# A change to a kernel

A Trainium2 kernel in raw Bass. Each change is traced through the code before it is run; then its result is given, and at the end why.

## The inputs

The reference program's inputs, by name, type and shape:

~~~text
x: float32 [4, 256, 48, 48]
L0_conv_w1: float32 [128, 256, 7, 7]
L0_conv_b1: float32 [128]
L0_conv_w2: float32 [49, 128, 1, 1]
L0_conv_b2: float32 [49]
L0_conv_bn_gamma: float32 [49]
L0_conv_bn_beta: float32 [49]
L0_conv_bn_mean: float32 [49]
L0_conv_bn_var: float32 [49]
L0_ffn_Wr: float32 [256, 8]
L0_ffn_br: float32 [8]
L0_ffn_W1: float32 [8, 256, 512]
L0_ffn_b1: float32 [8, 512]
L0_ffn_W2: float32 [8, 512, 256]
L0_ffn_b2: float32 [8, 256]
L0_ffn_gamma: float32 [256]
L0_ffn_beta: float32 [256]
~~~

## The kernel

This version passes the check below. Parts that the changes do not touch are left out, as marked.

~~~python
from contextlib import ExitStack
import concourse.bass as bass
from concourse import mybir
from concourse.bass import ds
ALU = mybir.AluOpType
ACT = mybir.ActivationFunctionType
F32 = mybir.dt.float32
F32R = mybir.dt.float32r
F16 = mybir.dt.float16
U32 = mybir.dt.uint32
AX = mybir.AxisListType
P = 128
B, C, HH, WW = 4, 256, 48, 48
KS = 7
ROWS = [3, 0, 1, 2, 4, 5, 6]
TAPS = KS * KS
SIDE = HH // 2
IMGS = B * 4
PIX = SIDE * SIDE
N = IMGS * PIX
SB = N // B
CC = C // P
CMID = 128
TR = 4
TT = TR * SIDE
NT = SIDE // TR
BI = IMGS // B
MO = 6
TILES = SIDE // MO
# ... lines 30 to 35 left out
V_TURNS = CC * NT // 2
OG = 16
# ... lines 38 to 45 left out
BN_STEPS = 5
SIG_STEPS = 7
class Steps:
    def __init__(self, eng, sem, run, per, first=0):
        self.eng, self.sem, self.base, self.n = eng, sem, run * per, first
    def did(self, ins):
        self.n += 1
        ins.then_inc(self.sem, 1)
    def settle(self):
        after(self.eng, self.sem, self.base + self.n)
    def at(self, n):
        assert self.n == n, (self.n, n)
# ... lines 58 to 74 left out
def toom_tables():
    import numpy as np
    data, taps, back = np.zeros((NP, NP)), np.zeros((NP, KS)), np.zeros(NP)
    for k in range(NP):
# ... lines 79 to 81 left out
        if k < NP - 1:
            norm = np.prod([POINTS[k] - p for p in roots])
            taps[k] = [POINTS[k] ** j for j in range(KS)]
        else:
            norm = 1.0
            taps[k, KS - 1] = 1.0
# ... lines 88 to 93 left out
def data_table():
    import numpy as np
    data = toom_tables()[0]
    t = np.zeros((TR, SIDE, NP, TR, TILES), np.float32)
    for tile in range(TILES):
        for q in range(NP):
            w = MO * tile + q - KS // 2
            if 0 <= w < SIDE:
                for row in range(TR):
                    t[row, w, :, row, tile] = data[:, q]
    return t.reshape(TT, VCOLS)
def tap_table():
    import numpy as np
    taps = toom_tables()[1]
    t = np.zeros((OG, KS, NP, OG), np.float32)
    for o in range(OG):
        t[o, :, :, o] = taps.T
    return t.reshape(OG * KS, NP * OG)
def conv_phase(nc, xt, w1g, b1, w2, b2, bn_gamma, bn_beta, bn_mean, bn_var, ident_d, data_d, tap_d, xn_d, attn_d):
    PIECES = CC * KS
    OGS = CMID // OG
# ... lines 115 to 121 stand in the diff
    with ExitStack() as ctx:
        def sb(name, shape, dt):
            return ctx.enter_context(nc.sbuf_tensor(name, shape, dt))
        def ps(name, shape):
            return ctx.enter_context(nc.psum_tensor(name, shape, F32))
        def sem(name):
            return ctx.enter_context(nc.semaphore(name))
        U = sb("U", [P, 2, NP, PIECES, CMID], F16)
        V = sb("V", [P, 2, 2, NP, CC, BI, ROWT], F16)
        xa = sb("xa", [TT, XBUFS, NT, C], F32)
        work = sb("work", [P, 15 * BW], F32)
        E = sb("E", [TT, BI, NT * TAPS + EPAD - TAPS], F32)
        spare = sb("spare", [1, 1], F32)
        ident = sb("ident", [P, P], F32)
        Td = sb("Td", [TT, VCOLS], F32)
        Gt = sb("Gt", [OG * KS, NP * OG], F32)
        st = sb("st", [TT, 2, NT, 6], F32)
        mv = sb("mv", [TT, 2, NT, 2], F32)
        ve = sb("ve", [TT, 2, NT], F32)
# ... lines 141 to 146 left out
        w2s = sb("w2s", [TAPS, CMID], F32)
        w2T = sb("w2T", [CMID, TAPS], F32)
        bnp = sb("bnp", [TAPS, 8], F32)
        brow = sb("brow", [1, NT, TAPS], F32)
        ones = sb("ones", [P, P], F32)
        b1s = sb("b1s", [CMID, 1], F32)
        mags = sb("mags", [OG * KS, OGS], F32)
        sg = sb("sg", [P, PAIRS_OG, 4], F32)
        dg = sb("dg", [OG * KS, 2, OG * KS], F32)
# ... lines 156 to 159 left out
        aTs = work[0:TAPS, 12 * BW:15 * BW].bitcast(F16).rearrange("p (i a n) -> p i a n", i=2, a=2)
        pM = ps("pM", [P, 3, 512])
        pV = ps("pV", [P, 2, 512])
        pL = ps("pL", [P, 512])
        pA = ps("pA", [P, 2, 512])
        par_loaded = sem("par_loaded")
# ... lines 166 to 172 left out
        bound_ready = sem("bound_ready")
        sig_step = sem("sig_step")
# ... lines 175 to 177 left out
        bn_step = sem("bn_step")
        bn_rstd = sem("bn_rstd")
        w2_turned = sem("w2_turned")
        w2_ready = sem("w2_ready")
# ... lines 182 to 200 left out
        wst = ([V[:, 1].rearrange("p b k c i n -> p (b k c i n)").bitcast(F32)[
                   0:OG * KS, g * KS * C:(g + 1) * KS * C] for g in range(W_IN_V)]
               + [work[0:OG * KS, g * KS * C:(g + 1) * KS * C] for g in range(OGS - W_IN_V)])
        Gs = work[0:OG * KS, (OGS - W_IN_V) * KS * C:15 * BW].rearrange("p (a n) -> p a n", a=2)
        spots = U[:, :, :, :, CMID - 2 * OG:CMID].bitcast(F32).rearrange("p a k z n -> p (a k z) n")
        def u_out(a, u):
            pair, piece = u // U_PAIR, 2 * (u % U_PAIR)
            return U[:, a, :, piece:piece + 2, 2 * pair * OG:2 * (pair + 1) * OG].rearrange("p k z n -> p z k n")
        def u_in(u):
            banks = pA if u % 2 else pM[:, 0:2]
            return banks[:, :, 0:BW].rearrange("p z (k n) -> p z k n", n=2 * OG)
        def v_place(m):
            n, j = m // V_TURNS, m % V_TURNS
            return n, j // (V_TURNS // CC), j % (V_TURNS // CC)
# ... lines 215 to 223 left out
        def l_bank(b, i):
            return (pL, pV[:, 0, :], pV[:, 1, :], pM[:, 0, :])[i] if b == B - 1 else pL
        def a_bank(b, i, h):
            return pM[:, 1 + h, :] if b == B - 1 and i % 2 else pA[:, h, :]
        def load_w(eng, g):
            eng.dma_start(wst[g], w1g[g * OG * KS:(g + 1) * OG * KS, :]).then_inc(w_loaded[g], 16)
        block = ctx.enter_context(nc.Block())
        @block.sync
        def _(sp):
            def load_x(n):
                s = n % XBUFS
                if n >= XBUFS:
                    sp.wait_ge(v_turned, V_TURNS * (n - XBUFS + 1))
# ... lines 237 to 251 left out
            sp.dma_start(ident[:, :], ident_d).then_inc(id_loaded, 16)
# ... lines 253 to 257 left out
            sp.dma_start(w2s[:, :], w2).then_inc(par_loaded, 16)
            for k, v in enumerate((b2, bn_gamma, bn_beta, bn_mean, bn_var)):
                sp.dma_start(bnp[:, k:k + 1], v).then_inc(par_loaded, 16)
            sp.dma_start(b1s[:, :], b1).then_inc(par_loaded, 16)
# ... lines 262 to 280 left out
        def _(pool):
            nc.gpsimd.memset(mhalf[:, :], -0.5).then_inc(set_up, 1)
            nc.gpsimd.memset(ones[:, :], 1.0).then_inc(set_up, 1)
            nc.gpsimd.memset(E[:, :, NT * TAPS:], 0.0).then_inc(set_up, 1)
            pool.wait_ge(set_up, POOL_SET)
            def rsqrt(n):
# ... lines 287 to 291 left out
                nc.gpsimd.tensor_tensor(shift[:, n % 2], nmean[:, n % 2], rstd[:, n % 2],
                                        ALU.mult).then_inc(rstd_step, 1)
# ... lines 294 to 296 left out
            pool.wait_ge(bn_step, 1)
            nc.gpsimd.tensor_tensor(bnp[:, 6:7], bnp[:, 5:6], mhalf[0:TAPS, 0:1], ALU.pow).then_inc(bn_rstd, 1)
# ... lines 299 to 301 left out
        def _(act):
            def normalise_x(n):
                act.wait_ge(rstd_step, 2 * (n + 1))
                for t in range(NT):
                    last = nc.scalar.activation(xa[:, n % XBUFS, t, :], xa[:, n % XBUFS, t, :], ACT.Identity,
                                                bias=shift[:, n % 2, t:t + 1], scale=rstd[:, n % 2, t:t + 1])
                last.then_inc(xn_ready, 1)
            def magnitude(g):
                act.wait_ge(w_loaded[g], 16)
                if g > 0:
                    act.wait_ge(mag_ready, g)
                nc.scalar.activation(spots[0:OG * KS, 0:KS * C // OG, :], wst[g].rearrange("p (r n) -> p r n", n=OG), ACT.Abs,
                                     accum_out=mags[:, g:g + 1]).then_inc(mag_ready, 1)
            def v_high(m):
                b = m // (BI * V_TURNS)
                act.wait_ge(v_turned, m + 1)
                if b >= 2:
                    act.wait_ge(m_ready, NP * (b - 1))
                nc.scalar.copy(v_out(0, m), v_in(m)).then_inc(vhi_ready, 1)
            def u_high(u):
                act.wait_ge(u_turned, u + 1)
                nc.scalar.copy(u_out(0, u), u_in(u)).then_inc(uhi_ready, 1)
            def copy_m(b, p):
                act.wait_ge(m_ready, NP * b + 2 * p + 1)
                if p >= 2:
                    act.wait_ge(y_step, y_pair(b, p - 2))
                elif b > 0:
                    act.wait_ge(y_step, y_pair(b - 1, (4, 3)[p]))
                nc.scalar.activation(msb[:, p % 2, :], pM[:, (NP * b + 2 * p) % 3, 0:BW], ACT.Copy,
                                     scale=BACK[2 * p]).then_inc(m_copied, 1)
            def relu(b, i):
                act.wait_ge(y_step, (b + 1) * Y_STEPS)
                k = ydata[:, i * PIX:(i + 1) * PIX]
                nc.scalar.activation(k, k, ACT.Relu, bias=b1s[:, 0:1], scale=back_w[:, 0:1]).then_inc(k1_ready, 1)
            def exp(b, i):
                act.wait_ge(sm_step, shifted(b, i))
                nc.scalar.activation(E[:, i, 0:NT * TAPS], E[:, i, 0:NT * TAPS], ACT.Exp).then_inc(exp_ready, 1)
            def a_high(b, i):
                n = BI * b + i
                if n >= 2:
                    act.wait_ge(at_stored[n % 2], 16 * (n // 2))
                for h in range(2):
# ... lines 344 to 379 stand in the diff
                    if b < B - 1:
                        v_high(m)
                    if b > 0 and k == 0:
                        for i in range(BI):
                            relu(b - 1, i)
                    if k % 2 == 1 and k // 2 < PAIRS:
                        copy_m(b, k // 2)
                    if LN_SLOT.get(k - 1) is not None and BI * (b + 1) + LN_SLOT[k - 1] < IMGS:
                        normalise_x(BI * (b + 1) + LN_SLOT[k - 1])
                    if b < B - 1:
                        v_high(m + 1)
                    if b > 0 and 1 <= k <= BI:
                        exp(b - 1, k - 1)
                    if b > 0 and 4 <= k < 4 + BI:
                        a_high(b - 1, k - 4)
            for i in range(BI):
                relu(B - 1, i)
            for i in range(BI):
# ... lines 398 to 401 left out
        def _(dve):
            tt, stt = nc.vector.tensor_tensor, nc.vector.scalar_tensor_tensor
            Et = E[:, :, 0:NT * TAPS].rearrange("p i (t k) -> p i t k", k=TAPS)
            def ln(n):
                i = n % 2
                s = Steps(dve, ln_step, n, LN_STEPS)
                dve.wait_ge(x_loaded[n % XBUFS], 16 * (n // XBUFS + 1))
                for t in range(NT):
                    s.did(nc.vector.bn_stats(st[:, i, t, :], xa[:, n % XBUFS, t, :]))
                s.settle()
                carry(nc, spare[0:1, 0:1])
                for t in range(NT):
                    s.did(nc.vector.bn_aggr(mv[:, i, t, :], st[:, i, t, :]))
                s.settle()
                after(dve, rstd_step, 2 * n - 2)
                s.did(nc.vector.tensor_scalar(ve[:, i, :], mv[:, i, :, 1], 1e-6, None, ALU.add))
                s.did(nc.vector.tensor_scalar(nmean[:, i, :], mv[:, i, :, 0], -1.0, None, ALU.mult))
                s.at(LN_STEPS)
            def v_low(m):
                dve.wait_ge(vhi_ready, m + 1)
                tt(v_out(1, m), v_in(m), v_out(0, m), ALU.subtract).then_inc(vlo_ready, 1)
            def u_low(u):
                dve.wait_ge(uhi_ready, u + 1)
                tt(u_out(1, u), u_in(u), u_out(0, u), ALU.subtract).then_inc(u_ready, 1)
            def tap_scale(pair):
                if pair == 0:
                    dve.wait_ge(id_loaded, 16)
                for a in range(2):
                    dve.wait_ge(mag_ready, 2 * pair + a + 1)
                    nc.vector.tensor_scalar(dg[:, a, :], ident[0:OG * KS, 0:OG * KS], mags[:, 2 * pair + a:2 * pair + a + 1], None,
                                            ALU.mult).then_inc(mags_spread, 1)
                s = Steps(dve, sig_step, pair, SIG_STEPS)
                t, mine = sg[:, pair], slice(2 * pair * OG, 2 * (pair + 1) * OG)
                dve.wait_ge(bound_ready, pair + 1)
                s.did(nc.vector.tensor_reduce(t[:, 0:1], pL[:, 2 * P:2 * P + 2 * OG * KS], AX.X, ALU.max))
                s.settle()
                s.did(nc.vector.tensor_scalar(t[:, 0:1], t[:, 0:1], 2.0 ** -100, 2.0 ** 100, ALU.max, ALU.min))
                s.settle()
                s.did(nc.vector.tensor_scalar(t[:, 1:2].bitcast(U32), t[:, 0:1].bitcast(U32), 0x7F800000, None,
                                              ALU.bitwise_and))
                s.settle()
                s.did(nc.vector.tensor_scalar(t[:, 2:3], t[:, 1:2], 2.0 ** -TAP_BITS, None, ALU.mult))
                s.settle()
                s.did(nc.vector.reciprocal(t[:, 3:4], t[:, 2:3]))
                s.settle()
                if pair == 0:
                    dve.wait_ge(tap_loaded, 16)
                if pair >= 2:
                    dve.wait_ge(u_turned, U_PAIR * (pair - 1))
                s.did(nc.vector.tensor_scalar(Gs[:, pair % 2, :], Gt[:, :], t[0:OG * KS, 3:4], None, ALU.mult))
                s.did(nc.vector.tensor_copy(back_w[mine, :], t[mine, 2:3]))
                s.at(SIG_STEPS)
            y = [ydata.rearrange("p (r o t) -> p o r t", o=MO, t=TILES)[:, o] for o in range(MO)]
            def tiles_of(a):
                return a.rearrange("p (r t) -> p r t", t=TILES)
            def y_points(b, p):
                s = Steps(dve, y_step, b, Y_STEPS, 0 if p == 0 else 8 * p - 6)
                dve.wait_ge(m_copied, PAIRS * b + p + 1)
                dve.wait_ge(m_ready, NP * b + 2 * p + 2)
                m, a = pM[:, (NP * b + 2 * p + 1) % 3, 0:BW], POINTS[2 * p]
                s.did(stt(sd[:, p % 2, 0, :], m, BACK[2 * p + 1], msb[:, p % 2, :], ALU.mult, ALU.add))
                s.did(stt(sd[:, p % 2, 1, :], m, -BACK[2 * p + 1], msb[:, p % 2, :], ALU.mult, ALU.add))
                if p == 0:
                    return
                s.settle()
                if p == 1:
                    after(dve, logits_ready, BI * b)
                    for o in range(MO):
                        s.did(stt(y[o], tiles_of(sd[:, 1, o % 2, :]), a ** o, tiles_of(sd[:, 0, o % 2, :]),
                                  ALU.mult, ALU.add))
                else:
                    for o in range(MO):
                        s.did(stt(y[o], tiles_of(sd[:, p % 2, o % 2, :]), a ** o, y[o], ALU.mult, ALU.add))
            def y_end(b, which):
                s = Steps(dve, y_step, b, Y_STEPS, Y_STEPS - 2 + which)
                s.settle()
                k, o = ((NP - 2, 0), (NP - 1, MO - 1))[which]
                dve.wait_ge(m_ready, NP * b + k + 1)
                m = tiles_of(pM[:, (NP * b + k) % 3, 0:BW])
                s.did(stt(y[o], m, BACK[k], y[o], ALU.mult, ALU.add))
            def shift_logits(b, i):
                s = Steps(dve, sm_step, b, SM_STEPS, SHIFTED[i] - 3)
                L = l_bank(b, i)[0:TT, 0:NT * TAPS].rearrange("p (t k) -> p t k", t=NT)
                dve.wait_ge(logits_ready, BI * b + i + 1)
                s.did(nc.vector.tensor_reduce(mx[:, i, :], L, AX.X, ALU.max))
                s.settle()
                s.did(nc.vector.tensor_scalar(mx[:, i, :], mx[:, i, :], 0.0, None, ALU.max))
                s.settle()
                after(dve, aT_ready, 2 * (BI * (b - 1) + i + 1))
                s.did(stt(Et[:, i], L, 0.0, mx[:, i, :, None].broadcast_to([TT, NT, TAPS]),
                          ALU.max, ALU.subtract))
                s.at(SHIFTED[i])
            def normalise(b, i):
                s = Steps(dve, sm_step, b, SM_STEPS, NORMED[i] - 4)
                dve.wait_ge(exp_ready, BI * b + i + 1)
                s.did(nc.vector.tensor_reduce(sm[:, i, :], Et[:, i], AX.X, ALU.add))
                s.settle()
                s.did(nc.vector.reciprocal(sm[:, i, :], sm[:, i, :]))
                s.settle()
                s.did(nc.vector.tensor_scalar(sm[:, i, :], sm[:, i, :], ATT_SCALE, None, ALU.mult))
                s.settle()
                s.did(tt(Et[:, i], Et[:, i], sm[:, i, :, None].broadcast_to([TT, NT, TAPS]), ALU.mult))
                s.at(NORMED[i])
            def a_low(b, i):
                n = BI * b + i
                for h in range(2):
                    dve.wait_ge(ahi_ready, 2 * n + h + 1)
# ... lines 509 to 549 stand in the diff
                    if b < B - 1:
                        v_low(m)
                    if k == 0 and b > 0:
                        y_end(b - 1, 1)
                    if k % 2 == 0 and k > 0:
                        y_points(b, k // 2 - 1)
                    if k == NP - 1:
                        y_end(b, 0)
                    if b > 0 and 1 <= k <= BI:
                        shift_logits(b - 1, k - 1)
                    if b > 0 and 2 <= k < 2 + BI:
                        normalise(b - 1, k - 2)
                    if LN_SLOT.get(k) is not None and BI * (b + 1) + LN_SLOT[k] < IMGS:
                        ln(BI * (b + 1) + LN_SLOT[k])
                    if b < B - 1:
                        v_low(m + 1)
                    if b > 0 and 4 <= k < 4 + BI:
                        a_low(b - 1, k - 4)
            y_end(B - 1, 1)
# ... lines 569 to 578 left out
        def _(pe):
            def turn_v(m):
                n, c, g = v_place(m)
                if m % V_TURNS == 0:
                    pe.wait_ge(xn_ready, n + 1)
                if m >= 2:
                    pe.wait_ge(vlo_ready, m - 1)
                for r in range(2):
                    last = nc.tensor.matmul(v_in(m)[:, :, r * TR * TILES:(r + 1) * TR * TILES],
                                            xa[:, n % XBUFS, 2 * g + r, c * P:(c + 1) * P], Td[:, :],
                                            start=True, stop=True)
                last.then_inc(v_turned, 1)
            def turn_u(u):
                pair = u // U_PAIR
                if u % U_PAIR == 0:
                    pe.wait_ge(sig_step, SIG_STEPS * (pair + 1))
                if u >= 2:
                    pe.wait_ge(u_ready, u - 1)
                for z in range(2):
                    piece = 2 * (u % U_PAIR) + z
                    c, row = piece // KS, ROWS[piece % KS]
                    for a in range(2):
                        last = nc.tensor.matmul(u_in(u)[:, z, :, a * OG:(a + 1) * OG],
                                                wst[2 * pair + a][:, row * C + c * P:row * C + (c + 1) * P],
                                                Gs[:, pair % 2, :], start=True, stop=True)
                last.then_inc(u_turned, 1)
            def bound(pair):
                pe.wait_ge(mags_spread, 2 * (pair + 1))
                nc.tensor.matmul(pL[:, 2 * P:2 * P + 2 * OG * KS], ones[0:OG * KS, :], dg[:, :, :].rearrange("p a n -> p (a n)"),
                                 start=True, stop=True).then_inc(bound_ready, 1)
            def product(b, k, piece, hi_u, hi_v, start, stop):
                c, d = piece // KS, ROWS[piece % KS] - KS // 2
                first, end = TILES * max(0, -d), TILES * min(SIDE, SIDE - d)
                out = pM[:, (NP * b + k) % 3, 0:BW].rearrange("p (i n) -> p i n", i=BI)
                return nc.tensor.matmul(out[:, :, first:end], U[:, hi_u, k, piece, :],
                                        V[:, b % 2, hi_v, k, c, :, first + TILES * d:end + TILES * d],
                                        start=start, stop=stop)
            def conv(b, k, c):
                g = NP * b + k
                if c == 0:
                    if k == 0:
                        pe.wait_ge(vlo_ready, V_TURNS * BI * (b + 1))
                    if g >= 3:
                        pb, pk = (g - 3) // NP, (g - 3) % NP
                        if pk == NP - 1:
                            pe.wait_ge(y_step, (pb + 1) * Y_STEPS)
                        elif pk == NP - 2:
                            pe.wait_ge(y_step, (pb + 1) * Y_STEPS - 1)
                        elif pk % 2:
                            pe.wait_ge(y_step, y_pair(pb, pk // 2))
                        else:
                            pe.wait_ge(m_copied, PAIRS * pb + pk // 2 + 1)
                for piece in range(c * KS, (c + 1) * KS):
# ... lines 632 to 636 left out
            def logits(b, i):
# ... lines 638 to 641 left out
                    pe.wait_ge(sm_step, shifted(b, i - 1))
                L = l_bank(b, i)[0:TT, 0:NT * TAPS]
                nc.tensor.matmul(L, ones[0:1, 0:TT], brow[:, :, :].rearrange("p t k -> p (t k)"),
                                 start=True, stop=False)
                for t in range(NT):
                    at = i * PIX + t * TT
                    last = nc.tensor.matmul(L[:, t * TAPS:(t + 1) * TAPS], ydata[:, at:at + TT], w2T[:, :],
                                            start=False, stop=(t == NT - 1))
                last.then_inc(logits_ready, 1)
            def turn_a(b, i):
                n = BI * b + i
                pe.wait_ge(sm_step, b * SM_STEPS + NORMED[i])
                if b == B - 1 and i > 1:
                    pe.wait_ge(alo_ready, 2 * (n - 1))
                elif n > 0:
                    pe.wait_ge(alo_ready, 2 * n if b < B - 1 or i == 0 else 2 * (n - i))
                for h in range(2):
                    for t in range(3):
                        at = (3 * h + t) * TAPS
# ... lines 661 to 691 stand in the diff
                for k in range(NP):
                    for c in range(CC):
                        if b < B - 1:
                            turn_v(V_TURNS * BI * (b + 1) + 2 * k + c)
                        conv(b, k, c)
                    if b > 0 and k < BI:
                        logits(b - 1, k)
                    if b > 0 and 3 <= k < 3 + BI:
                        turn_a(b - 1, k - 3)
            for i in range(BI):
                logits(B - 1, i)
            for i in range(BI):
                turn_a(B - 1, i)
BLK = 3
R = KS // 2
EDGE = [w for w in range(SIDE) if w < R or w >= SIDE - R]
G0 = TT + SIDE * (TR - 1 - R - 1) + (SIDE - 1 - R)
GW = G0 + SIDE * (R - 1) + R + TT + TT
HHS = [(d, h) for d in (-1, 0, 1) for h in range(TR) if (d, h) not in ((-1, TR - 1), (1, 0))]
# ... lines 711 to 713 left out
SLOT = 4
# ... lines 715 to 718 left out
def spread_table():
    import numpy as np
    g = np.zeros((TAPS, len(EDGE) + 1, GW), np.float16)
    for v, w in enumerate([SIDE // 2] + EDGE):
        for ki in range(KS):
            for kj in range(KS):
                if 0 <= w + kj - R < SIDE:
                    g[ki * KS + kj, v, SIDE * ki + kj + G0] = 1
    return g
def attend_phase(nc, xt, xn_d, attn_d, spread_d, t_d, tn_d, mean, const_loads):
    with ExitStack() as ctx:
# ... lines 730 to 734 left out
        aT = sb("aT", [TAPS, 2, GI * PIX], F16)
# ... lines 736 to 738 left out
        X = sb("X", [TT, 2, NT, 2, C], F16)
# ... lines 740 to 742 left out
        ones = sb("ones2", [TT, 1], F32)
# ... lines 744 to 774 left out
        SUM_COLS = SLOT * 2 * BT
        LATE = 2
        SUMS = B + LATE
# ... lines 778 to 813 left out
        def _(pool):
# ... lines 815 to 817 left out
            nc.gpsimd.memset(ones[:, :], 1.0).then_inc(a_zeroed, 1)
            pool.wait_ge(a_zeroed, 4)
            def scale(n):
# ... lines 821 to 825 left out
                nc.gpsimd.tensor_tensor(shift[:, n % 2], nmean[:, :], rstd[:, n % 2],
                                        ALU.mult).then_inc(rstd_step, 1)
            def accumulate(n):
# ... lines 829 to 831 left out
                first = tn[:, (n - 1) % 2] if n % BI == 1 else a
                nc.gpsimd.tensor_tensor(a, first, tn[:, n % 2], ALU.add).then_inc(acc_step, 1)
# ... lines 834 to 837 left out
        def spread_out(eng, copy, g, parity, done, between):
# ... lines 839 to 842 left out
            for u in range(parity, NU, 2):
# ... lines 844 to 847 left out
                at = h * SIDE + k * SLOT
                copy(A[:, d + 1, :, at:at + SLOT],
                     pS[0:TT, u % SBANKS, 0:SLOT * 2 * BT].rearrange("p (w n) -> p n w", w=SLOT)).then_inc(done, 1)
        @block.scalar
        def _(act):
            act.dma_start(G[:, :, :], spread_d).then_inc(g_loaded, 16)
            def x_high(n):
# ... lines 855 to 857 left out
                nc.scalar.copy(X[:, n % 2, :, 0, :], xn[:, n % 2]).then_inc(xhi_ready, 1)
# ... lines 859 to 875 left out
            for n in range(IMGS):
                if n % GI == 0:
                    spread_out(act, nc.scalar.copy, n // GI, 0, a_by_act, x_high)
# ... lines 879 to 887 left out
        def _(dve):
            def x_low(n):
                dve.wait_ge(xhi_ready, n + 1)
                nc.vector.tensor_tensor(X[:, n % 2, :, 1, :], xn[:, n % 2], X[:, n % 2, :, 0, :],
                                        ALU.subtract).then_inc(xlo_ready, 1)
            def sums(n):
                s = Steps(dve, t_step, n, T_STEPS)
# ... lines 895 to 898 left out
                for u in range(3):
                    dve.wait_ge(o_ready, 3 * n + u + 1)
                    s.did(nc.vector.scalar_tensor_tensor(
                        ts_[:, n % 2, 2 * u:2 * u + 2, :].rearrange("p t c -> p (t c)"),
                        pO[0:TT, (3 * n + u) % OBANKS, :], 1.0 / ATT_SCALE,
                        xr[:, n % 2, 2 * u:2 * u + 2, :].rearrange("p t c -> p (t c)"), ALU.mult, ALU.add))
                s.at(T_SUMS)
            def statistics(n):
                s = Steps(dve, t_step, n, T_STEPS, T_SUMS)
                s.settle()
                for t in range(NT):
                    s.did(nc.vector.bn_stats(st[:, t, :], ts_[:, n % 2, t, :]))
                s.settle()
                for t in range(NT):
                    s.did(nc.vector.bn_aggr(mv[:, t, :], st[:, t, :]))
                s.settle()
                after(dve, rstd_step, 2 * n)
                s.did(nc.vector.tensor_scalar(ve[:, :], mv[:, :, 1], 1e-5, None, ALU.add))
                s.did(nc.vector.tensor_scalar(nmean[:, :], mv[:, :, 0], -1.0, None, ALU.mult))
                s.at(T_STEPS)
# ... lines 919 to 933 left out
            nc.vector.tensor_scalar(means, total[:, :, 0:B], 1.0 / SB, None, ALU.mult).then_inc(mean_ready, 1)
            for e in range(LATE):
                dve.wait_ge(mean_ready, e + 1)
                nc.vector.scalar_tensor_tensor(means[:, :, B - 1:B], total[:, :, B + e:B + e + 1], 1.0 / SB,
                                               means[:, :, B - 1:B], ALU.mult, ALU.add).then_inc(mean_ready, 1)
            dve.wait_ge(mean_ready, LATE + 1)
        @block.tensor
        def _(pe):
            pe.wait_ge(g_loaded, 16)
            def spread_taps(g):
                pe.wait_ge(at_loaded, 16 * (g + 1))
                a = aT[:, :, :].rearrange("p a (n i) -> p (a n) i", i=TT)
                for u, (d, h, k) in enumerate(ITEMS):
                    after(pe, a_by_dve if u % 2 else a_by_act, (NU * g + u - SBANKS) // 2 + 1)
                    for w in range(k * SLOT, (k + 1) * SLOT):
                        at = TT * d - SIDE * (h - R) - (w - R) + G0
                        v = 1 + EDGE.index(w) if w in EDGE else 0
                        o = (w % SLOT) * 2 * BT
                        last = nc.tensor.matmul(pS[0:TT, u % SBANKS, o:o + 2 * BT],
                                                G[:, v, at:at + TT], a[:, :, h * SIDE + w % MO * TILES + w // MO],
# ... lines 954 to 957 left out
            def attend(n):
                pe.wait_ge(xlo_ready, n + 1)
                for u in range(3):
# ... lines 961 to 963 left out
                    for t in (2 * u, 2 * u + 1):
                        terms = [(d, a, x) for d in (-1, 0, 1) if 0 <= t + d < NT
                                 for a, x in ((0, 0), (0, 1), (1, 0))]
                        for k, (d, a, x) in enumerate(terms):
                            last = nc.tensor.matmul(
                                pO[0:TT, (3 * n + u) % OBANKS, (t % 2) * C:(t % 2 + 1) * C],
                                A[:, d + 1, a * BT + (n % GI) * NT + t, :], X[:, n % 2, t + d, x, :],
                                start=(k == 0), stop=(k == len(terms) - 1))
                    last.then_inc(o_ready, 1)
            def sum_tokens(e, c):
                at = SUM_COLS + c * SUMS + e
                for t in range(NT):
                    tokens = acc[:, e, t] if e < B else tn[:, (IMGS - LATE + e - B) % 2, t]
                    last = nc.tensor.matmul(pS[:, 0, at:at + 1], tokens[:, c * P:(c + 1) * P],
                                            ones[:, :], start=(t == 0), stop=(t == NT - 1))
# ... lines 979 to 1004 left out
def ffn_phase(nc, mean, consts, t_d, tn_d, ew1, eb1, ew2, eb2, out):
    ident, wrs, brs, gam, bet = consts
    with ExitStack() as ctx:
# ... lines 1008 to 1011 left out
        ones = sb("ones3", [P, P], F32)
# ... lines 1013 to 1077 left out
        def _(sp):
# ... lines 1079 to 1091 left out
            def load_experts(b):
# ... lines 1093 to 1100 left out
                for k, e in enumerate(chosen):
                    sp.dma_start(b1r[:, k], ew_b(eb1, e)).then_inc(b_loaded, 16)
                    sp.dma_start(b2r[:, k], eb2[ds(e, 1), :].broadcast_to([P, C])).then_inc(b_loaded, 16)
# ... lines 1104 to 1126 left out
        def _(pool):
            nc.gpsimd.memset(ones[:, :], 1.0).then_inc(c_set, 1)
            nc.gpsimd.memset(mhalf[:, :], -0.5).then_inc(c_set, 1)
            pool.wait_ge(c_set, 2)
            def add_bias(b, m):
# ... lines 1132 to 1138 left out
                nc.gpsimd.tensor_tensor(tnb[:, s], tnk[:, s], b2c[:, 1:2, :].broadcast_to([P, CT, C]),
                                        ALU.add).then_inc(bias_added, 1)
                nc.gpsimd.tensor_tensor(tb[:, s], tk[:, s], bet[:, None, :].broadcast_to([P, CT, C]),
                                        ALU.add).then_inc(bias_added, 1)
# ... lines 1143 to 1154 left out
        def _(act):
# ... lines 1156 to 1161 left out
            def split_w1(b):
                if not is_first(b):
                    act.wait_ge(h_ready, JB * CHUNKS * b)
                for k in range(TOPK):
                    act.wait_ge(w1_loaded[k], 16 * (b + 1))
                    nc.scalar.copy(w1h[:, k], w1r[:, k]).then_inc(w1hi_ready, 1)
# ... lines 1168 to 1174 left out
            def take_x(b, m):
# ... lines 1176 to 1179 left out
                nc.scalar.copy(xh[:, s], pT[:, :, 0:CN]).then_inc(xh_ready, 1)
# ... lines 1181 to 1213 left out
        def _(dve):
            tt, stt = nc.vector.tensor_tensor, nc.vector.scalar_tensor_tensor
            s = Steps(dve, r_step, 0, R_STEPS)
            def do(ins):
                s.did(ins)
                s.settle()
            def softmax_shift(src, dst, col):
                do(nc.vector.tensor_reduce(rc[:, col:col + 1], src, AX.X, ALU.max))
                do(nc.vector.tensor_scalar(dst, src, rc[:, col:col + 1], None, ALU.subtract))
            def softmax_divide(src, dst, col):
                do(nc.vector.tensor_reduce(rc[:, col:col + 1], src, AX.X, ALU.add))
                do(nc.vector.reciprocal(rc[:, col:col + 1], rc[:, col:col + 1]))
                do(nc.vector.tensor_scalar(dst, src, rc[:, col:col + 1], None, ALU.mult))
# ... lines 1227 to 1231 left out
            do(nc.vector.tensor_scalar(r[:, 5, :], pT[0:B, 0, 64:64 + EXPERTS], float(SB), None, ALU.mult))
            do(nc.vector.reciprocal(r[:, 5, :], r[:, 5, :]))
            do(nc.vector.tensor_scalar(r[:, 5, :], r[:, 5, :], CAPACITY, 1.0, ALU.mult, ALU.min))
            do(tt(r[:, 6, :], r[:, 5, :], r[:, 4, :], ALU.mult))
# ... lines 1236 to 1240 left out
            do(tt(rc[:, 4:5], r[:, 0, 1:2], r[:, 0, 0:1], ALU.subtract))
            dve.wait_ge(r_exp, 3)
            do(nc.vector.tensor_scalar(rc[:, 6:7], rc[:, 5:6], 1.0, None, ALU.add))
            do(nc.vector.reciprocal(wv[:, 0:1], rc[:, 6:7]))
            do(tt(wv[:, 1:2], rc[:, 5:6], wv[:, 0:1], ALU.mult))
            do(tt(wdiag[:, :, :], ident[0:B, 0:B, None].broadcast_to([B, B, TOPK]),
                  wv[:, None, :].broadcast_to([B, B, TOPK]), ALU.mult))
            s.at(R_STEPS)
# ... lines 1249 to 1251 left out
            def split_w1(b):
                for k in range(TOPK):
                    dve.wait_ge(w1hi_ready, TOPK * b + k + 1)
                    tt(w1l[:, k], w1r[:, k], w1h[:, k].bitcast(F32), ALU.subtract).then_inc(w1_step, 1)
                s = Steps(dve, bias_step, b, 3)
# ... lines 1257 to 1261 left out
                s.did(nc.vector.tensor_scalar(b2c[:, 0, :], b2r[:, 0, :], wbc[:, ds(TOPK * b, 1)], None,
                                              ALU.mult))
                s.settle()
                s.did(stt(b2c[:, 1, :], b2r[:, 1, :], wbc[:, ds(TOPK * b + 1, 1)], b2c[:, 0, :],
                          ALU.mult, ALU.add))
            def split_w2(b):
                for k in range(TOPK):
                    dve.wait_ge(w2hi_ready, 2 * b + k + 1)
                    stt(w2l[:, k], w2r[:, k], wbc[:, ds(TOPK * b + k, 1)], w2h[:, k].bitcast(F32),
                        ALU.mult, ALU.subtract).then_inc(w2_step, 1)
            def take_x(b, m):
                n, sl = CHUNKS * b + m, m % 2
                dve.wait_ge(xh_ready, n + 1)
                tt(xl[:, sl], pT[:, :, 0:CN], xh[:, sl].bitcast(F32), ALU.subtract).then_inc(xl_ready, 1)
            def split_hidden(b, m, blocks):
                n, sl = CHUNKS * b + m, m % 2
                for j in blocks:
                    dve.wait_ge(gelu_done, JB * n + j + 1)
                    tt(gl[:, sl, j, :], gf[:, j % 2, :], gh[:, sl, j, :].bitcast(F32),
                       ALU.subtract).then_inc(g_step, 1)
            def sum_up(b, m):
                n, sl = CHUNKS * b + m, m % 2
                s = Steps(dve, z_step, n, Z_ALL)
                s.settle()
                dve.wait_ge(bias_added, 2 * (n + 1))
                def add(t):
                    dve.wait_ge(y_ready, CT * n + t + 1)
                    s.did(tt(z[:, t, :], pY[:, (CT * m + t) % 2, 0:C], tnb[:, sl, t, :], ALU.add))
                def stats(t):
                    s.did(nc.vector.bn_stats(st[:, t, :], z[:, t, :]))
                add(0)
                for t in range(1, CT):
                    add(t)
                    s.settle()
                    stats(t - 1)
                stats(CT - 1)
                s.settle()
# ... lines 1299 to 1301 left out
                s.settle()
                s.did(nc.vector.tensor_scalar(ve[:, :], mv[:, :, 1], 1e-5, None, ALU.add))
                s.at(Z_VE)
            def finish(b, m):
                n, sl = CHUNKS * b + m, m % 2
                s = Steps(dve, z_step, n, Z_ALL, Z_VE)
                for t in range(CT):
                    s.did(stt(z[:, t, :], z[:, t, :], mv[:, t, 0:1], gam[:, :], ALU.subtract, ALU.mult))
                s.settle()
# ... lines 1311 to 1313 left out
                for t in range(CT):
                    s.did(stt(o[:, sl, t, :], z[:, t, :], rstd[:, t:t + 1], tb[:, sl, t, :],
                              ALU.mult, ALU.add))
                s.at(Z_ALL)
# ... lines 1318 to 1343 left out
        def _(pe):
# ... lines 1345 to 1348 left out
            nc.tensor.matmul(pT[0:B, 1, 0:EXPERTS], ones[0:1, 0:B], brs[:, :],
                             start=False, stop=True).then_inc(r_pe, 1)
            pe.wait_ge(r_step, 5)
            nc.tensor.matmul(pT[0:B, 0, 64:64 + EXPERTS], ones[0:B, 0:B], r[:, 4, :],
                             start=True, stop=True).then_inc(r_pe, 1)
            pe.wait_ge(r_step, R_STEPS)
            nc.tensor.matmul(pT[:, 1, 64:64 + TOPK * B], ones[0:B, :],
# ... lines 1356 to 1358 left out
            def turn_x(b, m):
# ... lines 1360 to 1362 left out
                for c in range(CC):
                    for t in range(CT):
                        last = nc.tensor.transpose(pT[:, c, t * P:(t + 1) * P],
                                                   tnk[:, s, t, c * P:(c + 1) * P], ident[:, :])
# ... lines 1367 to 1406 left out
def program(nc, xt, w1g, b1, w2, b2, bn_gamma, bn_beta, bn_mean, bn_var, wr, br, ew1, eb1, ew2, eb2,
            gamma, beta, ident_d, spread_d, data_d, tap_d, out):
    xn_d = nc.dram_tensor("xn_scratch", (N, C), F32, kind="Internal").ap()
    attn_d = nc.dram_tensor("attn_scratch", (TAPS, 2, N), F16, kind="Internal").ap()
# ... lines 1411 to 1413 left out
    with ExitStack() as ctx:
# ... lines 1415 to 1417 left out
        consts = ident, wrs, brs, gam, bet = (sb("ident3", [P, P]), sb("wrs", [P, CC, EXPERTS]),
                                              sb("brs", [1, EXPERTS]), sb("gam", [P, C]), sb("bet", [P, C]))
        const_loads = [(ident[:, :], ident_d), (wrs[:, :, :], wr.rearrange("(c p) e -> p c e", p=P)),
                       (brs[:, :], br), (gam[:, :], gamma.broadcast_to([P, C])),
                       (bet[:, :], beta.broadcast_to([P, C]))]
        attend_phase(nc, xt, xn_d, attn_d, spread_d, t_d, tn_d, mean, const_loads)
        ffn_phase(nc, mean, consts, t_d, tn_d, ew1, eb1, ew2, eb2, out)
def kernel(**inputs):
# ... lines 1426 to 1431 left out
    w1 = a["L0_conv_w1"].reshape(CMID // OG, OG, C, KS, KS)
    arrays = {
        "xt": parity_order(a["x"]).reshape(N, C),
        "w1g": w1.transpose(0, 1, 4, 3, 2).reshape(CMID * KS, KS * C),
        "b1": a["L0_conv_b1"].reshape(CMID, 1),
        "w2": a["L0_conv_w2"].reshape(TAPS, CMID),
        "b2": a["L0_conv_b2"].reshape(TAPS, 1),
        "bn_gamma": a["L0_conv_bn_gamma"].reshape(TAPS, 1),
        "bn_beta": a["L0_conv_bn_beta"].reshape(TAPS, 1),
        "bn_mean": a["L0_conv_bn_mean"].reshape(TAPS, 1),
        "bn_var": a["L0_conv_bn_var"].reshape(TAPS, 1),
# ... lines 1443 to 1450 left out
        "ident": np.eye(P, dtype=np.float32),
# ... lines 1452 to 1464 left out
~~~

## The check

Each version is built for the chip and then run in the instruction-level simulator with its race detector on. The run must end, and the outputs must be finite and agree with the reference within bounds. A version can fail by a data race, a semaphore race, a deadlock, NaN or inf, wrong values, a read of memory that it has not written, or a refusal by the build. The simulator fills memory that was never written with NaN and refuses most reads of bytes that still belong to an earlier tile.

## Change 1, to the kernel above

~~~diff
--- before.py
+++ after.py
@@ -115,7 +115,8 @@
     PAIRS_OG = OGS // 2
     U_TURNS = PAIRS_OG * PIECES // 2
     U_PAIR = PIECES // 2
-    U_HALF = 4
+    MAGS_FIRST, MAGS_THEN = (1, 4), (1, 3)
+    LN_AT, NORM_AT, SCALE_AT = 0, 2, 5
     XBUFS = 3
     POOL_SET = 3
     BACK = [float(v) for v in toom_tables()[2]]
@@ -344,36 +345,26 @@
                     act.wait_ge(aT_ready, 2 * n + h + 1)
                     nc.scalar.copy(aTs[:, n % 2, 0, h * 3 * TT:(h + 1) * 3 * TT],
                                    a_bank(b, i, h)[0:TAPS, 0:3 * TT]).then_inc(ahi_ready, 1)
-            def v_highs(n):
-                for j in range(V_TURNS):
-                    v_high(V_TURNS * n + j)
-            def u_highs(pair):
+            normalise_x(0)
+            normalise_x(1)
+            for j in range(V_TURNS):
+                v_high(j)
+                if j in MAGS_FIRST:
+                    magnitude(MAGS_FIRST.index(j))
+            for pair in range(PAIRS_OG):
                 for j in range(U_PAIR):
                     u_high(U_PAIR * pair + j)
-            normalise_x(0)
-            normalise_x(1)
-            v_highs(0)
-            magnitude(0)
-            normalise_x(2)
-            magnitude(1)
-            v_highs(1)
-            magnitude(2)
-            u_highs(0)
-            magnitude(3)
-            v_highs(2)
-            magnitude(4)
-            normalise_x(3)
-            magnitude(5)
-            u_highs(1)
-            magnitude(6)
-            magnitude(7)
-            act.wait_ge(w2_turned, 2)
-            nc.scalar.copy(w2T[:, :], pL[:, 0:TAPS]).then_inc(w2_ready, 1)
-            nc.scalar.copy(brow[:, :, :], pL[0:1, None, P:P + TAPS].broadcast_to([1, NT, TAPS])).then_inc(w2_ready, 1)
-            u_highs(2)
-            v_highs(3)
-            normalise_x(BI)
-            u_highs(3)
+                    if j < V_TURNS and pair + 1 < BI:
+                        v_high(V_TURNS * (pair + 1) + j)
+                    if j in MAGS_THEN and pair + 1 < PAIRS_OG:
+                        magnitude(2 * (pair + 1) + MAGS_THEN.index(j))
+                    if j == NORM_AT and pair + 2 <= BI:
+                        normalise_x(pair + 2)
+                if pair == 1:
+                    act.wait_ge(w2_turned, 2)
+                    nc.scalar.copy(w2T[:, :], pL[:, 0:TAPS]).then_inc(w2_ready, 1)
+                    nc.scalar.copy(brow[:, :, :], pL[0:1, None, P:P + TAPS].broadcast_to([1, NT, TAPS])
+                                   ).then_inc(w2_ready, 1)
             for b in range(B):
                 for k in range(NP):
                     m = V_TURNS * BI * (b + 1) + 2 * k
@@ -509,41 +500,31 @@
                     cols = slice(h * 3 * TT, (h + 1) * 3 * TT)
                     tt(aTs[:, n % 2, 1, cols], a_bank(b, i, h)[0:TAPS, 0:3 * TT], aTs[:, n % 2, 0, cols],
                        ALU.subtract).then_inc(alo_ready, 1)
-            def v_lows(n):
-                for j in range(V_TURNS):
-                    v_low(V_TURNS * n + j)
-            def u_lows(pair, first, end):
-                for j in range(first, end):
-                    u_low(U_PAIR * pair + j)
             ln(0)
             ln(1)
-            v_lows(0)
-            ln(2)
-            v_lows(1)
-            dve.wait_ge(par_loaded, 16 * 7)
-            s = Steps(dve, bn_step, 0, BN_STEPS)
-            s.did(nc.vector.tensor_scalar(bnp[:, 5:6], bnp[:, 4:5], 1e-5, None, ALU.add))
-            s.did(tt(bnp[:, 0:1], bnp[:, 0:1], bnp[:, 3:4], ALU.subtract))
+            for j in range(V_TURNS):
+                v_low(j)
             tap_scale(0)
-            u_lows(0, 0, U_PAIR)
-            tap_scale(1)
-            v_lows(2)
-            ln(3)
-            u_lows(1, 0, U_HALF)
-            tap_scale(2)
-            u_lows(1, U_HALF, U_PAIR)
-            dve.wait_ge(bn_rstd, 1)
-            s.did(tt(bnp[:, 7:8], bnp[:, 6:7], bnp[:, 1:2], ALU.mult))
-            s.settle()
-            s.did(nc.vector.tensor_scalar(w2s[:, :], w2s[:, :], bnp[:, 7:8], None, ALU.mult))
-            s.did(stt(bnp[:, 0:1], bnp[:, 0:1], bnp[:, 7:8], bnp[:, 2:3], ALU.mult, ALU.add))
-            s.at(BN_STEPS)
-            u_lows(2, 0, U_HALF)
-            tap_scale(3)
-            u_lows(2, U_HALF, U_PAIR)
-            v_lows(3)
-            ln(BI)
-            u_lows(3, 0, U_PAIR)
+            for pair in range(PAIRS_OG):
+                for j in range(U_PAIR):
+                    u_low(U_PAIR * pair + j)
+                    if j < V_TURNS and pair + 1 < BI:
+                        v_low(V_TURNS * (pair + 1) + j)
+                    if j == LN_AT and pair + 2 <= BI:
+                        ln(pair + 2)
+                    if j == SCALE_AT and pair + 1 < PAIRS_OG:
+                        tap_scale(pair + 1)
+                if pair == 0:
+                    dve.wait_ge(par_loaded, 16 * 7)
+                    s = Steps(dve, bn_step, 0, BN_STEPS)
+                    s.did(nc.vector.tensor_scalar(bnp[:, 5:6], bnp[:, 4:5], 1e-5, None, ALU.add))
+                    s.did(tt(bnp[:, 0:1], bnp[:, 0:1], bnp[:, 3:4], ALU.subtract))
+                    dve.wait_ge(bn_rstd, 1)
+                    s.did(tt(bnp[:, 7:8], bnp[:, 6:7], bnp[:, 1:2], ALU.mult))
+                    s.settle()
+                    s.did(nc.vector.tensor_scalar(w2s[:, :], w2s[:, :], bnp[:, 7:8], None, ALU.mult))
+                    s.did(stt(bnp[:, 0:1], bnp[:, 0:1], bnp[:, 7:8], bnp[:, 2:3], ALU.mult, ALU.add))
+                    s.at(BN_STEPS)
             for b in range(B):
                 for k in range(NP):
                     m = V_TURNS * BI * (b + 1) + 2 * k
@@ -661,31 +642,22 @@
                         last = nc.tensor.transpose(a_bank(b, i, h)[0:EPAD, t * TT:(t + 1) * TT],
                                                    E[:, i, at:at + EPAD], ident[0:TT, 0:TT])
                     last.then_inc(aT_ready, 1)
-            def turn_vs(n):
-                for j in range(V_TURNS):
-                    turn_v(V_TURNS * n + j)
-            def turn_us(pair, first, end):
-                for j in range(first, end):
-                    turn_u(U_PAIR * pair + j)
             pe.wait_ge(tab_loaded, 16)
             pe.wait_ge(set_up, POOL_SET)
-            turn_vs(0)
-            turn_vs(1)
+            for j in range(V_TURNS):
+                turn_v(j)
             bound(0)
-            turn_us(0, 0, U_PAIR)
-            bound(1)
-            turn_vs(2)
-            turn_us(1, 0, U_HALF)
-            bound(2)
-            turn_us(1, U_HALF, U_PAIR)
-            pe.wait_ge(bn_step, BN_STEPS)
-            nc.tensor.transpose(pL[:, 0:TAPS], w2s[:, :], ident[0:TAPS, 0:TAPS]).then_inc(w2_turned, 1)
-            nc.tensor.transpose(pL[0:1, P:P + TAPS], bnp[:, 0:1], ident[0:TAPS, 0:TAPS]).then_inc(w2_turned, 1)
-            turn_us(2, 0, U_HALF)
-            bound(3)
-            turn_us(2, U_HALF, U_PAIR)
-            turn_vs(3)
-            turn_us(3, 0, U_PAIR)
+            for pair in range(PAIRS_OG):
+                for j in range(U_PAIR):
+                    turn_u(U_PAIR * pair + j)
+                    if j < V_TURNS and pair + 1 < BI:
+                        turn_v(V_TURNS * (pair + 1) + j)
+                    if j == SCALE_AT and pair + 1 < PAIRS_OG:
+                        bound(pair + 1)
+                if pair == 0:
+                    pe.wait_ge(bn_step, BN_STEPS)
+                    nc.tensor.transpose(pL[:, 0:TAPS], w2s[:, :], ident[0:TAPS, 0:TAPS]).then_inc(w2_turned, 1)
+                    nc.tensor.transpose(pL[0:1, P:P + TAPS], bnp[:, 0:1], ident[0:TAPS, 0:TAPS]).then_inc(w2_turned, 1)
             pe.wait_ge(w2_ready, 2)
             pe.wait_ge(u_ready, U_TURNS)
             for b in range(B):
~~~

### Trace

1. Hunks in diff order.
- Constants: `U_HALF` goes; `MAGS_FIRST=(1,4)`, `MAGS_THEN=(1,3)`, `LN_AT=0`, `NORM_AT=2`, `SCALE_AT=5` come.
- Scalar: `v_high`, `u_high`, `magnitude` and `normalise_x` interleave. The `w2T`/`brow` copies out of `pL` move to the end of pair 1.
- Vector: `v_low`, `u_low`, `ln` and `tap_scale` interleave. The whole batch-norm block runs at the end of pair 0.
- Tensor: `turn_v`, `turn_u` and `bound` interleave. The two transposes into `pL` move to the end of pair 0.
- No shape, buffer or operand changes.

2. Counts. `V_TURNS`=2*6//2=6, `PIECES`=14, `U_PAIR`=7, `PAIRS_OG`=4, `U_TURNS`=28. V turns: 0..5 first, then pairs 0, 1, 2 add 6..11, 12..17, 18..23 (`pair + 1 < BI`). That is 24, what `vlo_ready, V_TURNS * BI * (b + 1)` needs at b=0. U turns are 0..27 on all three engines. `ln` and `normalise_x` run 0, 1, then 2, 3, 4; pair 3 gives 5<=4, false. Magnitudes run 0,1 / 2,3 / 4,5 / 6,7, and `tap_scale`/`bound` run 0..3. The main loop starts with the same counts as before.

3. Can the start hang? Scalar: v_high 0,1, magnitude 0, v_high 2,3,4, magnitude 1, v_high 5. Tensor `turn_v(5)` needs `vlo_ready` 4, met by `v_low(3)`, which needs `v_high(3)`. Vector finishes `v_low(5)`, then `tap_scale(0)` needs `mag_ready` 1 and 2; both are issued before `v_high(5)`. `bound(0)` follows `turn_v(5)` and needs `mags_spread` 2. `sig_step` reaches 7 and `turn_u(0)` goes. No cycle here.

4. Pair 0. At j=0 vector does `u_low(0)`, `v_low(6)`, `ln(2)`. Scalar needs `rstd_step` 6 at j=2, which follows `ln(2)`. At j=5 tensor does `turn_u(5)` (`u_ready` 4), `turn_v(11)` (`vlo_ready` 10), `bound(1)`. Vector reaches `tap_scale(1)` after `v_low(11)`; `mag_ready` 4 came at scalar j=3. At j=6 `turn_u(6)` waits only for `u_ready` 5. Closed.

5. Batch norm. Vector raises `bn_step` to 2, then waits `bn_rstd` before `ln(3)`. Formerly `ln(3)` came between them. Would Pool want `ln(3)` before its `pow`? The Pool lines before `pool.wait_ge(bn_step, 1)` are left out. Formerly `bn_step` 1 also came after `ln(2)` and before `ln(3)`, so three normalisations first is compatible, but the printed lines do not prove it. The tail settles at 3, covering `bnp[:, 0:1]` and `bnp[:, 7:8]`, and ends at 5. `par_loaded` 112 is seven loads.

6. Middle and last pairs. Pair 1: `turn_u(7)` needs `sig_step` 14, from `tap_scale(1)`. `turn_v(12)` needs `xn_ready` 3, set in pair 0. `tap_scale(2)` waits `u_turned` 7, already met. Pair 2: `turn_v(18)` needs `xn_ready` 4, set at scalar pair 1, j=2. `tap_scale(3)` waits `u_turned` 14. `turn_u(21)` needs `sig_step` 28. Everything it needs precedes it on each engine.

7. Sync loads. `load_x(3)` waits `v_turned` 6, which now depends on magnitude 0. `load_x(4)` waits `v_turned` 12, which now also depends on `id_loaded`, `tap_loaded` and groups 0..2. The position of those loads relative to `load_x(4)` is left out. This dependence is new and stays a residual risk.

8. `spots` covers U columns 96..127, where magnitude writes scratch. Pairs 0..2 write columns 0..95. `u_high(21)` waits `u_turned` 22, which needs `sig_step` 28, hence `mag_ready` 8. No scratch write can land after pair 3's data.

9. `Gs` and `dg`. `Gs[:, 0]` is rewritten for pair 2 after `u_turned` 7, `Gs[:, 1]` for pair 3 after 14. `dg` is rewritten only after the preceding `tap_scale` waited for `bound_ready`. `u_in` alternates `pM[:, 0:2]` and `pA`; `if u >= 2: pe.wait_ge(u_ready, u - 1)` frees the banks. The bank of `v_in` is left out, and its protection by `vlo_ready, m - 1` is unchanged.

10. `pL`, tensor writes. `bound` writes columns 256..479, the transposes 0..48 and 128..176, all in one bank. The transposes wait `bn_step` 5, after `tap_scale(1)` settled its reduction. `bound(2)` runs before `turn_u(13)`, while scalar copies `pL` after `u_high(13)`, which waits `u_turned` 14. So that write is finished before the copy. The Trainium skill's PSUM page says a `first_mm` clears only bits, so the transposed data survive `bound(2)`.

11. Could `bound(3)` overtake the scalar copies? It follows `turn_u(19)`, which waits `u_ready` 18; that needs `u_high(17)`, queued after the copies on the strict-FIFO scalar engine. Closed, and `tap_scale(3)` reads later still.

12. Is the scalar copy ordered against the reduction in `tap_scale(2)`? The reduction waits `bound_ready` 3. The copy waits `w2_turned` 2 and `u_turned` 14. `turn_u(13)` needs only `u_ready` 12, so no semaphore orders the two reads of one bank. The PSUM page says scalar and vector reads of one bank and quadrant at the same instant collide. In time, vector is already waiting at `bound_ready`, and its read is 224 columns. Scalar must first see four fp32 matmuls of `turn_u(13)` and then finish a 768-element `u_high(13)`. The reduction should be over well before. No write is involved, so the values stay right unless unordered read pairs are counted as a conflict.

13. `w2_ready` 2 and `u_ready` 28 still gate the main loop. Group data in `V[:, 1]` and `work` are last read by `turn_u(27)` and the magnitudes, before image 4 turns.

14. Weighing. The printed waits form no cycle, counts match, and every write-involving pair is ordered. The riskiest access is the copy of `pL[:, 0:TAPS]`; against tensor writes it is closed by `act.wait_ge(u_turned, u + 1)` with u=13 and, for `bound(3)`, by `pe.wait_ge(u_ready, u - 1)`. Residual risks are the read pair of step 12, as a bank conflict, and a hang through the unseen sync or Pool order. The forecast is a pass, held with moderate confidence.

Verdict before the run: it passes the check (chance of passing: 62 in 100).

### Result

The version failed with a data race.

~~~text
PsumBankConflict: PSUM bank conflict (core 0): Activation READ(pL) and the earlier DVE READ(pL) both use PSUM bank 5, partitions 0-31, and nothing orders them: the earlier instruction is DVE instruction #117 and engine Activation is only synchronized with DVE instructions through #116.
Prior Instruction I-1090 : DVE TensorReduce wait:S[bound_ready]>=3 out=[dt.float32@sg_set+8:[[16, 128], [1, 1]]] in=[dt.float32@pL_set+256:[[512, 128], [1, 224]]] op=AluOpType.max axis=AxisListType.X  update:S[sig_step]++1
Current Instruction I-379 : ACT TensorCopy wait:S[w2_turned]>=2 out=[dt.float32@w2T_set:[[49, 128], [1, 49]]] in=[dt.float32@pL_set:[[512, 128], [1, 49]]]  update:S[w2_ready]++1
~~~

## Trying a fix

Step 12 found this pair: I-1090 is the reduction in `tap_scale(2)`, DVE #117, and I-379 the `w2T` copy, both reading `pL` in bank 5. Scalar is synchronized only through #116. It must wait for that reduction's `sig_step` increment, number 2*7+1 = 15, covering `brow` too.

~~~diff
--- before.py
+++ after.py
@@ -363,4 +363,5 @@
                 if pair == 1:
                     act.wait_ge(w2_turned, 2)
+                    act.wait_ge(sig_step, 2 * SIG_STEPS + 1)
                     nc.scalar.copy(w2T[:, :], pL[:, 0:TAPS]).then_inc(w2_ready, 1)
                     nc.scalar.copy(brow[:, :, :], pL[0:1, None, P:P + TAPS].broadcast_to([1, NT, TAPS])
~~~

The wait puts both copies after the reduction. Increment 16 follows a settle at 15, so the count is unambiguous. No cycle appears: the reduction needs magnitudes 4 and 5, `u_high(12)` and `v_high(17)`, all earlier on scalar, and `bound(2)`, which needs neither copy. The reduction of `tap_scale(3)` follows `uhi_ready` 20, after the copies. The risk left is a later fault that this one hid, perhaps in left-out code; a pass is likely. Chance of passing: 87 in 100.

The patched version passed the check.

The run confirms that the added wait orders both copies after the reduction and that no later fault was hidden; the patched version was not run on a chip. It cures the fault; scalar work queued behind the copies now waits for that reduction too. "It must wait" is too strong: the vector instructions that raise `bn_step` from 2 to 5 placed after `tap_scale(2)`, with the transposes after `bound(2)`, as before the change, would also give the order. Those instructions moved alone would hang, because the transposes at the end of pair 0 would wait for `tap_scale(2)`, which waits for `bound(2)` behind them on the tensor queue.

## Why change 1 failed

Two engines' accesses to one PSUM bank and quadrant need an order, reads included. Before the change `bn_step` reached 5 only after `tap_scale(2)`, and the transposes waited for it, so `w2_turned` covered the reduction.

On a chip, the Trainium skill's PSUM page says a scalar read overlapping such a vector read raises `PSUM_COLLISION` and mostly returns wrong data. Whether these two overlap in time was not run.

The trace in hindsight. Step 12 found the exact pair and wrote "no semaphore orders the two reads of one bank". It then dismissed it by duration: "The reduction should be over well before." A duration orders nothing, and the check fails on a missing order.

Its inference that "the values stay right" because no write is involved is false for overlapping reads: a collision corrupts readers too. Step 14 leaned the same way by weighing "every write-involving pair" and leaving the read pair as a residual risk.

Step 12 also undercounted the order that exists. It said `turn_u(13)` "needs only `u_ready` 12", but `bound(2)` stands before it on the tensor queue and brings `mags_spread` 6. That order still stops short of the reduction. Comparing the old place of the vector instructions that raise `bn_step` from 2 to 5, behind `tap_scale(2)`, with the new one before it would have shown the lost edge.

The hang risk left open in steps 5 and 7 did not materialise: the patched version touches none of those lines and its run ended. Step 7 also called too much new: before the change `v_high(9)`, which `v_turned` 12 needs, already stood behind `magnitude(0)` and `magnitude(1)` on the scalar queue, so of groups 0..2 only group 2 is a new dependence of `load_x(4)`.

To carry over. When a block whose semaphore gates a PSUM access moves, list every other engine's access to that bank and quadrant, reads included, that the old wait covered, and require a semaphore chain between the two, in either direction. An expected duration, or the absence of a write, does not close such a pair.
